# A change to a kernel

A Trainium2 kernel in raw Bass. Each change is traced through the code before it is run; then its result is given, and at the end why.

## The inputs

From the reference program:

~~~python
kernel_name = 'mk_conv_seq_d2_conv_nhwc192_r4_908793'
~~~

The reference program's inputs, by name, type and shape:

~~~text
x: float32 [32, 56, 56, 48]
L0_conv_W1: float32 [16, 48]
L0_conv_b1: float32 [16]
L0_conv_W2: float32 [16, 16]
L0_conv_b2: float32 [16]
L0_conv_mask_token: float32 [8, 16]
L0_conv_Wh: float32 [2304, 16]
L0_conv_bh: float32 [2304]
L0_conv_Wd: float32 [16, 48]
L0_conv_bd: float32 [16]
L0_conv_Wu: float32 [48, 16]
L0_conv_bu: float32 [48]
L1_conv_ln1_g: float32 [48]
L1_conv_ln1_b: float32 [48]
L1_conv_w_qkv: float32 [48, 144]
L1_conv_b_qkv: float32 [144]
L1_conv_bias_table: float32 [169, 6]
L1_conv_w_proj: float32 [48, 48]
L1_conv_b_proj: float32 [48]
L1_conv_ln2_g: float32 [48]
L1_conv_ln2_b: float32 [48]
L1_conv_w_ffn1: float32 [3, 3, 48, 192]
L1_conv_bn1_scale: float32 [192]
L1_conv_bn1_shift: float32 [192]
L1_conv_w_ffn2: float32 [1, 1, 192, 48]
L1_conv_bn2_scale: float32 [48]
L1_conv_bn2_shift: float32 [48]
~~~

## The kernel

This version passes the check below. Parts that the changes do not touch are left out, as marked.

~~~python
from contextlib import ExitStack
import numpy as np
import concourse.bass as bass
from concourse import mybir
F32 = mybir.dt.float32
F32R = mybir.dt.float32r
ALU = mybir.AluOpType
ACT = mybir.ActivationFunctionType
AX = mybir.AxisListType
B, H, W, C = 32, 56, 56, 48
D, M = 16, 8
WS, SHIFT, HEADS = 7, 3, 6
HD = C // HEADS
HID = 4 * C
HA, HB = 128, HID - 128
N = WS * WS
NWC = W // WS
# ... lines 18 to 30 left out
BO = 64
PP = BO + C
T2 = WS * W
RC = H // WS
CHUNKS = RC * B // 2
QP = BO + N
VW = 2 * HD + 2
HN = HEADS * N
DUOS = NWC // 2
YW = W + 2
TY = WS * YW
# ... lines 42 to 63 left out
PACK2 = Pack({
    "wq": (PP, PP), "wk": (PP, PP), "wv": (PP, 2 * C), "wvd": (PP, PP), "wp": (PP, PP),
    "g1": (PP, 1), "be1": (PP, 1), "bq": (PP, 1), "bk": (PP, 1), "bv": (PP, 1), "bp": (PP, 1),
    "g2": (PP, 1), "be2": (PP, 1), "rel": (QP, HN), "masked": (QP, 4 * N),
    "center": (PP, PP), "sum": (PP, PP), "head": (PP, HEADS), "eps": (PP, 1),
    "couple": (2 * N, 2), "own": (2 * N, 2 * HD), "ident": (QP, QP), "pick": (QP, 2 * N),
# ... lines 70 to 74 left out
def layer0(nc, x, pack, x1s):
    ctx = ExitStack()
    with ctx:
        def sb(name, shape, dtype=F32):
            return ctx.enter_context(nc.sbuf_tensor(name, shape, dtype))
        def sem(name):
            return ctx.enter_context(nc.semaphore(name))
# ... lines 82 to 104 left out
        ps = [ctx.enter_context(nc.psum_tensor(f"pa{i}", [128, 512], F32)) for i in range(8)]
# ... lines 106 to 120 left out
        def w(name):
            return PACK1.at(cw, name)
# ... lines 123 to 126 left out
        block = ctx.enter_context(nc.Block())
        @block.sync
        def _(sp):
# ... lines 130 to 134 left out
            def store(k, g):
                wrap = SHIFT * W
                for start, end, chunks in ((0, 3, 3), (3, 5, 5), (5, RC - 1, C1)):
                    sp.wait_ge(x1_done, (g * C1 + chunks) * PAIRS + 1)
                    for p in range(PAIRS):
                        pair = g * PAIRS + p
                        sp.dma_start(x1s[start:end, pair, :, :].rearrange("n c t -> c n t"),
                                     xt[k][:, p, wrap + start * T2:wrap + end * T2].rearrange(
                                         "c (n t) -> c n t", n=end - start)).then_inc(x_out[k], 16)
                        if start == 0:
                            sp.dma_start(x1s[RC - 1, pair, :, T2 - wrap:T2], xt[k][:, p, 0:wrap]).then_inc(x_out[k], 16)
                        if end == RC - 1:
                            sp.dma_start(x1s[RC - 1, pair, :, 0:T2 - wrap], xt[k][:, p, wrap + end * T2:HW]).then_inc(x_out[k], 16)
# ... lines 148 to 173 left out
        def _(pe):
            pe.wait_ge(weights_in, 16)
            pe.wait_ge(wu_set, 1)
            with pe.Fori(0, GROUPS // 2) as gg:
                for k in range(2):
                    g = gg * 2 + k
                    pe.wait_ge(x_in[k], gg * (PAIRS * 16) + PAIRS * 16)
                    for c in range(C1 + 2):
                        if c == FIRST:
                            pe.wait_ge(x_rest_in[k], gg * (PAIRS * 16) + PAIRS * 16)
                        if c < C1:
                            if c == 1:
                                pe.wait_ge(x1_done, g * (C1 * PAIRS) + 1)
                            for p in range(PAIRS):
                                if c >= 2 and p % 2 == 0:
                                    pe.wait_ge(relu_done, (g * C1 + c - 2) * 2 + p // 2 + 1)
                                mm = pe.matmul(ps[2 * (c % 2) + p // 2][64 * (p % 2):64 * (p % 2) + 64, 0:T1],
                                               w("w1d"), xt[k][:, p, cols(c)], start=True, stop=True)
                                if p % 2 == 1:
                                    mm.then_inc(in_mm, 1)
# ... lines 194 to 220 left out
                    for c in range(C1 + 1):
                        if c < C1:
                            if c >= 2:
                                pe.wait_ge(gelu_done, g * C1 + c - 1)
                            for i, (weights, image) in enumerate(((cwt_hi, down_hi), (cwt_hi, down_lo), (cwt_lo, down_hi))):
                                if c == 0 and i == 2:
                                    pe.wait_ge(cwt_set, g + 1)
                                for t in range(TAPS):
                                    mm = pe.matmul(ps[c % 2][:, 0:T1], weights[:, t, :, :].rearrange("q i c -> q (i c)"),
                                                   image[:, c * R1 + t // 3:c * R1 + t // 3 + R1, t % 3:t % 3 + W],
                                                   start=i == 0 and t == 0, stop=i == 2 and t == TAPS - 1)
                            mm.then_inc(conv_done, 1)
                        if c >= 1:
                            pe.wait_ge(conv_split, g * C1 + c)
                            for p in range(PAIRS):
# ... lines 236 to 238 left out
                                for i, (weights, image) in enumerate(((wu_hi, conv_hi), (wu_lo, conv_hi), (wu_hi, conv_lo))):
                                    mm = pe.matmul(ps[2 + p][0:P1, 0:T1], weights[:, rows], image[:, (c - 1) % 2, :],
                                                   start=i == 0, stop=i == 2)
                                mm.then_inc(up_done, 1)
        @block.scalar
        def _(act):
            act.wait_ge(weights_in, 16)
            act.wait_ge(pad_zero, 1)
            with act.Fori(0, GROUPS // 2) as gg:
                for k in range(2):
                    g = gg * 2 + k
                    for c in range(C1 + 1):
                        if c < C1:
                            if c >= 2:
                                act.wait_ge(down_split, g * C1 + c - 1)
                            for q in range(2):
                                act.wait_ge(in_mm, (g * C1 + c) * 2 + q + 1)
                                for i in range(2):
                                    rows = slice(64 * q + 32 * i, 64 * q + 32 * i + 32)
                                    ins = act.activation(mid[rows, c % 2, :], ps[2 * (c % 2) + q][64 * i + 32:64 * i + 64, 0:T1],
                                                         ACT.Gelu_apprx_sigmoid, bias=w("bd")[rows, :])
                                ins.then_inc(down_done, 1)
                            act.wait_ge(down_done, (g * C1 + c) * 2 + 2)
                            act.activation(down_hi[:, 1 + c * R1:1 + (c + 1) * R1, 1:1 + W],
                                           mid[:, c % 2, :].rearrange("q (r n) -> q r n", r=R1), ACT.Copy).then_inc(down_hi_set, 1)
                        if c >= 1:
                            act.wait_ge(w2_done, g * C1 + c)
                            act.activation(feat[:, cols(c - 1)], ps[4 + (c - 1) % 2][:, 0:T1], ACT.Identity,
                                           bias=w("b2")).then_inc(feat_done, 1)
                    act.wait_ge(nmax_done, g + 1)
                    act.activation(mask[:, :], mask[:, :], ACT.Exp, bias=nmax[:, :],
                                   accum_out=lsum[:, :]).then_inc(exp_done, 1)
                    for c in range(C1):
# ... lines 272 to 276 left out
                        act.activation(conv_hi[:, c % 2, :], mid[:, c % 2, :], ACT.Copy).then_inc(conv_hi_set, 1)
        @block.vector
        def _(dve):
# ... lines 280 to 284 left out
            with dve.Fori(0, GROUPS // 2) as gg:
                for k in range(2):
                    g = gg * 2 + k
                    for c in range(C1 + 2):
                        if c < C1:
                            if c >= 2:
                                dve.wait_ge(w2_done, g * C1 + c - 1)
                            for q in range(2):
                                dve.wait_ge(down_done, (g * C1 + c) * 2 + q + 1)
                                for i in range(2):
                                    rows = slice(64 * q + 32 * i, 64 * q + 32 * i + 32)
                                    ins = dve.tensor_scalar(hidden[rows, c % 2, :], ps[2 * (c % 2) + q][64 * i:64 * i + 32, 0:T1],
                                                            w("b1")[rows, :], 0.0, op0=ALU.add, op1=ALU.max)
                                ins.then_inc(relu_done, 1)
# ... lines 299 to 311 left out
                    for c in range(C1):
# ... lines 313 to 315 left out
                        dve.tensor_tensor_reduce(out=hidden[:, c % 2, :], in0=ps[6 + c % 2][:, 0:T1], in1=feat[:, cols(c)],
                                                 scale=1.0, scalar=0.0, op0=ALU.mult, op1=ALU.add,
# ... lines 318 to 323 left out
                    for s in range(2):
                        dve.tensor_tensor(mrep[:, s, :, :], ps[4][:, 0:GI].unsqueeze(2).to_broadcast([128, GI, D]),
                                          ci[:, s, :].unsqueeze(1).to_broadcast([128, GI, D]),
# ... lines 327 to 333 left out
                    for i in range(GI):
                        ins = dve.tensor_scalar(cwt_hi[:, :, i, :], cw_hi[:, :, :], image[:, i:i + 1], None, op0=ALU.mult)
                    ins.then_inc(cwt_hi_set, 1)
                    dve.wait_ge(cw_lo_set, g + 1)
                    for i in range(GI):
                        ins = dve.tensor_scalar(cwt_lo[:, :, i, :], cw_lo[:, :, :], image[:, i:i + 1], None, op0=ALU.mult)
                    ins.then_inc(cwt_set, 1)
                    for c in range(C1):
                        for p in range(PAIRS):
                            dve.wait_ge(up_done, (g * C1 + c) * PAIRS + p + 1)
                            dve.scalar_tensor_tensor(out=xt[k][:, p, cols(c)], in0=ps[2 + p][0:P1, 0:T1],
                                                     scalar=w("bu"), in1=xt[k][:, p, cols(c)],
                                                     op0=ALU.add, op1=ALU.add).then_inc(x1_done, 1)
def attention(nc, x1s, pack, x2s, ys):
    ctx = ExitStack()
    with ctx:
        def sb(name, shape, dtype=F32):
            return ctx.enter_context(nc.sbuf_tensor(name, shape, dtype))
        def sem(name):
            return ctx.enter_context(nc.semaphore(name))
        cw = sb("cw2", [128, PACK2.width])
        wqs, wks, wvs = sb("wqs", [PP, PP]), sb("wks", [PP, PP]), sb("wvs", [PP, 2 * C])
        bqs, bks, bvs, bps = sb("bqs", [PP, 1]), sb("bks", [PP, 1]), sb("bvs", [PP, 1]), sb("bps", [PP, 1])
        bias = sb("bias", [QP, 2, 2, HN])
        xin = [sb(f"xin{a}", [PP, WS, XP]) for a in range(2)]
        xres = [sb(f"xres{a}", [PP, WS, W]) for a in range(2)]
        xc = sb("xc", [PP, T2])
        sum_r = sb("sum_r", [PP, PP], F32R)
        sq = sb("sq", [PP, T2])
        sq_hi, sq_lo = sb("sq_hi", [PP, T2], F32R), sb("sq_lo", [PP, T2], F32R)
        sq2_hi, sq2_lo = sb("sq2_hi", [PP, T2], F32R), sb("sq2_lo", [PP, T2], F32R)
        lnv = sb("lnv", [PP, T2])
        rstd = sb("rstd", [PP, T2])
        h = sb("h", [PP, NWC, 2, N])
        ks = sb("ks", [PP, NWC, N])
        q = [sb(f"q{a}", [PP, NWC, N]) for a in range(2)]
        kex = [sb(f"kex{a}", [PP, NWC, HEADS, N]) for a in range(2)]
        vs = [sb(f"vs{a}", [2 * N, NWC * 2 * (HEADS // 2), VW]) for a in range(2)]
        s_sb = [sb(f"s{i}", [QP, 2, HN]) for i in range(2)]
        mx = [sb(f"mx{i}", [QP, 2, HEADS]) for i in range(2)]
        pt = [sb(f"pt{d}", [2 * N, 2, HEADS // 2, 2, N]) for d in range(DUOS)]
        rden = [sb(f"rden{half}", [QP, 4 * HEADS]) for half in range(2)]
        on = [sb(f"on{a}", [QP, NWC, C]) for a in range(2)]
        ot = sb("ot", [PP, WS, W])
# ... lines 378 to 387 stand in the diff
            sem("folded"), sem("bias_mm"), sem("biases"), sem("bp_mm"), sem("tables"), sem("pad_set"))
        sum_set = sem("sum_set")
        sq_split, sq2_split = sem("sq_split"), sem("sq2_split")
        x_in = [sem(f"at_x_in{a}") for a in range(2)]
        x2_out = [sem(f"x2_out{a}") for a in range(2)]
        y_out = [sem(f"y_out{a}") for a in range(2)]
        xres_in = [sem(f"xres_in{a}") for a in range(2)]
        wrapped = sem("wrapped")
        center_mm, xc_copied, squared, var_mm, ln_done, rstd_done, h_done, h_twice = (
            sem("center_mm"), sem("xc_copied"), sem("squared"), sem("var_mm"), sem("ln_done"), sem("rstd_done"), sem("h_done"),
            sem("h_twice"))
        q_mm, q_set, k_mm, k_set, v_mm, v_set, kex_set = (
            sem("q_mm"), sem("q_set"), sem("k_mm"), sem("k_set"), sem("v_mm"), sem("v_set"), sem("kex_set"))
        rden_set, o_set, ot_mm, ot_set, proj_mm, x2_set = (
            sem("rden_set"), sem("o_set"), sem("ot_mm"), sem("ot_set"), sem("proj_mm"), sem("x2_set"))
        center2_mm, xc2_copied, squared2, var2_mm, ln2_done, rstd2_done, ymul_done, y_set = (
            sem("center2_mm"), sem("xc2_copied"), sem("squared2"), sem("var2_mm"), sem("ln2_done"), sem("rstd2_done"),
            sem("ymul_done"), sem("y_set"))
        s_mm, s_biased, max_done, shifted, pool_shifted, exp_done, t_mm, pt_set, pv_mm = (
            sem("s_mm"), sem("s_biased"), sem("max_done"), sem("shifted"), sem("pool_shifted"), sem("exp_done"), sem("t_mm"),
            sem("pt_set"), sem("pv_mm"))
        def w(name):
            return PACK2.at(cw, name)
        pairs = B // 2
        def each_chunk(body):
# ... lines 413 to 416 left out
            for low, start, end in ((0, 1, split), (1, split, last)):
                with body.engine.Fori(start, end) as m:
                    body(m * 2, m, 0, low)
                    body(m * 2 + 1, m, 1, low)
            body(CHUNKS - 2, last, 0, 1)
            body(CHUNKS - 1, last, 1, 1)
        def at_edges(n):
            if isinstance(n, int):
                return n >= 2, n >= 1, n + 1 < CHUNKS, n + 2 < CHUNKS
            return True, True, True, True
        def by_head(tile):
            return tile[:, :, :].rearrange("q i (h k) -> q (i h) k", h=HEADS)
        def windows(ap):
            return ap.rearrange("c (r w k) -> c w r k", r=WS, w=NWC)
        block = ctx.enter_context(nc.Block())
        @block.sync
        def _(sp):
            sp.dma_start(cw[:, :], pack).then_inc(weights_in, 16)
            def load(n, a):
                for i in range(2):
                    sp.dma_start(xin[a][BO * i:BO * i + C, :, 0:W],
                                 x1s[n, C * i:C * i + C, :].rearrange("c (r n) -> c r n", r=WS)).then_inc(x_in[a], 16)
            def store(n, a):
                sp.wait_ge(x2_set, n + 1)
                sp.wait_ge(y_set, n + 1)
                for i in range(2):
                    sp.dma_start(x2s[n, C * i:C * i + C, :].rearrange("c (r n) -> c r n", r=WS),
                                 xo[a][BO * i:BO * i + C, :, :]).then_inc(x2_out[a], 16)
                    sp.dma_start(ys[n, C * i:C * i + C, :].rearrange("c (r n) -> c r n", r=WS),
                                 y[a][BO * i:BO * i + C, :, :]).then_inc(y_out[a], 16)
# ... lines 447 to 449 left out
            def load_residual(n, a):
                if at_edges(n)[0]:
                    sp.wait_ge(x2_set, n - 1)
                for i in range(2):
                    sp.dma_start(xres[a][BO * i:BO * i + C, :, :],
                                 x1s[n, C * i:C * i + C, :].rearrange("c (r n) -> c r n", r=WS)).then_inc(xres_in[a], 16)
# ... lines 456 to 477 left out
        def _(pool):
            for a in range(2):
                ins = pool.memset(xin[a][:, :, :], 0.0)
            ins.then_inc(xin_zeroed, 1)
            for a in range(2):
                pool.memset(xres[a][:, :, :], 0.0)
                ins = pool.memset(y[a][:, :, :], 0.0)
            ins.then_inc(zeroed, 1)
            pool.wait_ge(weights_in, 16)
            for a in range(2):
                ins = pool.tensor_copy(vs[a][:, :, 2 * HD:VW],
                                       w("couple").unsqueeze(1).to_broadcast([2 * N, NWC * 2 * (HEADS // 2), 2]))
            ins.then_inc(vones_set, 1)
# ... lines 491 to 493 left out
            def split_squares2(n):
                pool.wait_ge(squared2, n + 1)
                pool.tensor_tensor(sq2_lo[:, :], sq2[:, :], sq2_hi[:, :], ALU.subtract).then_inc(sq2_split, 1)
            def before_twice(n):
                pool.wait_ge(h_done, n + 1)
                if at_edges(n)[1]:
# ... lines 500 to 502 left out
            def shift(n):
                pool.wait_ge(max_done, n * DUOS + 2)
                pool.tensor_tensor(by_head(s_sb[1]), by_head(s_sb[1]),
                                   mx[1][:, :, :].rearrange("q i h -> q (i h)").unsqueeze(2).to_broadcast([QP, 2 * HEADS, N]),
                                   ALU.subtract).then_inc(pool_shifted, 1)
            def keys(n, a):
                pool.wait_ge(k_set, n + 1)
                if at_edges(n)[0]:
                    pool.wait_ge(s_mm, n * DUOS - DUOS)
                for win in range(NWC):
                    ins = pool.tensor_tensor(kex[a][:, win, :, :],
                                             ks[:, win, :].unsqueeze(1).to_broadcast([PP, HEADS, N]),
                                             w("head").unsqueeze(2).to_broadcast([PP, HEADS, N]), ALU.mult)
                    if win % 2 == 1:
                        ins.then_inc(kex_set, 1)
            def normalize2(n, m, a):
                pool.wait_ge(rstd2_done, n + 1)
                if at_edges(n)[0]:
                    pool.wait_ge(y_out[a], m * 32)
                pool.tensor_tensor(y[a][:, :, 1:1 + W], xc2[:, :].rearrange("c (r n) -> c r n", r=WS),
                                   rstd2[:, :].rearrange("c (r n) -> c r n", r=WS), ALU.mult).then_inc(ymul_done, 1)
            def body(n, m, a, low):
                before2, before, after, after2 = at_edges(n)
# ... lines 526 to 531 left out
                    before_twice(n + 1)
                if before2:
                    normalize2(n - 2, m - 1, a)
                if after:
                    twice()
                    keys(n + 1, 1 - a)
            split_squares(0)
            before_twice(0)
            twice()
            keys(0, 0)
            body.engine = pool
            each_chunk(body)
            last = CHUNKS // 2 - 1
            split_squares2(CHUNKS - 2)
            normalize2(CHUNKS - 2, last, 0)
            split_squares2(CHUNKS - 1)
            normalize2(CHUNKS - 1, last, 1)
        @block.tensor
        def _(pe):
            pe.wait_ge(weights_in, 16)
            for i, name in enumerate(("wq", "wk", "wvd")):
                mm = pe.matmul(ps_m[0][0:PP, i:i + 1], w(name), w("be1"), start=True, stop=True)
            mm.then_inc(bias_mm, 1)
            pe.wait_ge(biases, 3)
# ... lines 556 to 563 stand in the diff
                pe.wait_ge(kex_set, n * DUOS + d + 1)
                if not isinstance(n, int) or n * DUOS + d >= 1:
                    pe.wait_ge(s_biased, n * DUOS + d)
                pe.nop(nofuse=True)
# ... lines 568 to 574 stand in the diff
                t = n * DUOS + d
                pe.wait_ge(exp_done, t + 1)
                if not isinstance(n, int) or t >= 1:
                    pe.wait_ge(pt_set, t)
                for i in range(2):
                    for j in range(HEADS // 2):
                        part = slice(j * 2 * N, (j + 1) * 2 * N)
                        mm = pe.transpose(ps_t[0:2 * N, i, j * 2 * BO:j * 2 * BO + QP], s_sb[d % 2][:, i, part], w("ident"))
                mm.then_inc(t_mm, 1)
            def values(n, half, a):
                pe.wait_ge(pt_set, n * DUOS + 2 * half + 2)
                if half == 0:
                    pe.wait_ge(v_set, n * 2 + 2)
                if not isinstance(n, int) or n * 2 + half >= 1:
                    pe.wait_ge(o_set, n * 2 + half)
                for i in range(4):
                    win = 4 * half + i
                    for j in range(HEADS // 2):
                        for img in range(2):
                            block = (win * 2 + img) * (HEADS // 2) + j
                            mm = pe.matmul(ps_o[BO * img:BO * img + N, (i * (HEADS // 2) + j) * VW:(i * (HEADS // 2) + j + 1) * VW],
                                           pt[win // 2][:, img, j, win % 2, :], vs[a][:, block, :], start=True, stop=True)
# ... lines 597 to 607 stand in the diff
                pe.matmul(ps_m[bank][0:PP, 0:T2], lhs, rhs, start=True, stop=True).then_inc(signal, 1)
            def sum_squares(bank, hi, lo, signal):
                pe.matmul(ps_m[bank][0:PP, 0:T2], sum_r[:, :], hi[:, :], start=True, stop=False)
                pe.matmul(ps_m[bank][0:PP, 0:T2], sum_r[:, :], lo[:, :], start=False, stop=True).then_inc(signal, 1)
            def center(n, a):
                pe.wait_ge(wrapped, n + 1)
                misc(0, w("center"), xin[a][:, :, SHIFT:XP], center_mm)
            def variance(n):
                pe.wait_ge(sq_split, n + 1)
                sum_squares(0, sq_hi, sq_lo, var_mm)
            def queries(n):
                pe.wait_ge(h_done, n + 1)
                misc(1, wqs[:, :], h[:, :, 0, :], q_mm)
            def keys(n):
                misc(0, wks[:, :], h[:, :, 0, :], k_mm)
            def value_rows(n, half):
                if half == 0:
                    pe.wait_ge(h_twice, n + 1)
                    pe.wait_ge(q_set, n + 1)
                else:
                    pe.wait_ge(k_set, n + 1)
                for i in range(4):
                    win = 4 * half + i
                    mm = pe.matmul(ps_m[1 - half][0:2 * N, i * 2 * C:(i + 1) * 2 * C],
                                   h[:, win, :, :].rearrange("c i k -> c (i k)"), wvs[:, :], start=True, stop=True)
# ... lines 633 to 645 stand in the diff
                pe.wait_ge(v_set, n * 2 + 2)
                if after:
                    center(n + 1, 1 - a)
                if before:
                    transposes(n - 1, 3)
                if before2:
                    center2(n - 2, a)
                scores(n, 1, a)
                if before:
                    values(n - 1, 1, 1 - a)
                if after:
                    variance(n + 1)
                transposes(n, 0)
# ... lines 659 to 665 stand in the diff
                transposes(n, 1)
                scores(n, 3, a)
                if after:
                    keys(n + 1)
                    value_rows(n + 1, 0)
                values(n, 0, a)
                if before:
                    outputs(n - 1, 1 - a)
                if after:
                    value_rows(n + 1, 1)
                transposes(n, 2)
                if before:
                    project(n - 1)
            pe.wait_ge(biases, 4)
            pe.wait_ge(sum_set, 1)
            pe.wait_ge(o_rows_set, 1)
            center(0, 0)
            variance(0)
            queries(0)
            pe.wait_ge(ln_done, 1)
            keys(0)
            pe.wait_ge(vones_set, 1)
            value_rows(0, 0)
            value_rows(0, 1)
            body.engine = pe
            each_chunk(body)
            n = CHUNKS - 1
            center2(n - 1, 0)
# ... lines 694 to 700 stand in the diff
            variance2(n)
        @block.scalar
        def _(act):
            act.preload_act_table_set("natural_log_exp_and_others")
            def wrap(n, m, a):
                act.wait_ge(x_in[a], m * 32 + 32)
                act.activation(xin[a][:, :, W:XP], xin[a][:, :, 0:SHIFT], ACT.Copy).then_inc(wrapped, 1)
            def centered(n):
                act.wait_ge(center_mm, n + 1)
                if at_edges(n)[1]:
                    act.wait_ge(h_done, n)
                act.activation(xc[:, :], ps_m[0][0:PP, 0:T2], ACT.Copy).then_inc(xc_copied, 1)
            def squares():
                act.activation(sq[:, :], ps_m[0][0:PP, 0:T2], ACT.Square)
                act.activation(sq_hi[:, :], ps_m[0][0:PP, 0:T2], ACT.Square).then_inc(squared, 1)
            def ln(n):
                act.wait_ge(var_mm, n + 1)
                act.activation(lnv[:, :], ps_m[0][0:PP, 0:T2], ACT.Ln, bias=w("eps"), scale=1 / C).then_inc(ln_done, 1)
            def rsqrt(n):
                act.wait_ge(ln_done, n + 1)
                act.activation(rstd[:, :], lnv[:, :], ACT.Exp, scale=-0.5).then_inc(rstd_done, 1)
            def queries(n, a):
                act.wait_ge(q_mm, n + 1)
                if at_edges(n)[0]:
                    act.wait_ge(s_mm, n * DUOS - DUOS)
                act.activation(q[a][:, :, :], ps_m[1][0:PP, 0:T2].rearrange("c (w k) -> c w k", w=NWC),
                               ACT.Identity, bias=bqs[:, :]).then_inc(q_set, 1)
            def keys(n):
                act.wait_ge(k_mm, n + 1)
                if at_edges(n)[1]:
                    act.wait_ge(kex_set, n * DUOS)
                act.activation(ks[:, :, :], ps_m[0][0:PP, 0:T2].rearrange("c (w k) -> c w k", w=NWC),
                               ACT.Identity, bias=bks[:, :]).then_inc(k_set, 1)
            def outputs(n):
                act.wait_ge(ot_mm, n + 1)
# ... lines 736 to 742 stand in the diff
                else:
                    act.wait_ge(shifted, n * (DUOS - 1) + (1, 0, 2, 3)[d])
                act.activation(s_sb[d % 2][:, :, :], s_sb[d % 2][:, :, :], ACT.Exp).then_inc(exp_done, 1)
            def transposed(n, d):
                t = n * DUOS + d
                act.wait_ge(t_mm, t + 1)
                if at_edges(n)[1]:
                    act.wait_ge(pv_mm, n * 2 + d // 2 - 1)
                act.activation(pt[d][:, :, :, :, :].rearrange("q i j u n -> q i (j u) n"),
                               ps_t[0:2 * N, :, 0:HEADS * BO].rearrange("q i (g n) -> q i g n", n=BO)[:, :, :, 0:N],
                               ACT.Copy).then_inc(pt_set, 1)
            def centered2(n):
# ... lines 755 to 766 stand in the diff
                    act.wait_ge(ymul_done, n)
                act.activation(rstd2[:, :], lnv2[:, :], ACT.Exp, scale=-0.5).then_inc(rstd2_done, 1)
            def y_affine(n, a):
                act.wait_ge(ymul_done, n + 1)
                act.activation(y[a][:, :, 1:1 + W], y[a][:, :, 1:1 + W], ACT.Identity, bias=w("be2"),
                               scale=w("g2")).then_inc(y_set, 1)
            def body(n, m, a, low):
                before2, before, after, after2 = at_edges(n)
                if before:
                    transposed(n - 1, 2)
                    exps(n - 1, 3)
                if after:
                    centered(n + 1)
                if before:
                    transposed(n - 1, 3)
                if after:
                    squares()
                exps(n, 0)
                if before2:
                    centered2(n - 2)
                if after:
                    ln(n + 1)
                transposed(n, 0)
# ... lines 790 to 809 left out
            act.wait_ge(zeroed, 1)
            act.wait_ge(xin_zeroed, 1)
            wrap(0, 0, 0)
            wrap(1, 0, 1)
            centered(0)
            squares()
            ln(0)
            rsqrt(0)
            queries(0, 0)
            keys(0)
            body.engine = act
            each_chunk(body)
            n = CHUNKS - 1
            transposed(n, 2)
            exps(n, 3)
            centered2(n - 1)
            transposed(n, 3)
            ln2(n - 1)
            rsqrt2(n - 1)
            outputs(n)
            y_affine(n - 1, 0)
            centered2(n)
            ln2(n)
            rsqrt2(n)
# ... lines 834 to 841 stand in the diff
            dve.tensor_scalar(wqs[:, :], w("wq"), w("g1"), SCALE, op0=ALU.mult, op1=ALU.mult).then_inc(folded, 1)
            dve.tensor_scalar(wks[:, :], w("wk"), w("g1"), None, op0=ALU.mult).then_inc(folded, 1)
            dve.tensor_scalar(wvs[:, :], w("wv"), w("g1"), None, op0=ALU.mult).then_inc(folded, 1)
            masked = w("masked").rearrange("q (s k) -> q s k", s=4)
            for s in range(4):
                dve.tensor_tensor(bias[:, s // 2, s % 2, :].rearrange("q (h k) -> q h k", h=HEADS),
                                  w("rel").rearrange("q (h k) -> q h k", h=HEADS),
                                  masked[:, s, :].unsqueeze(1).to_broadcast([QP, HEADS, N]), ALU.add).then_inc(tables, 1)
            dve.wait_ge(bias_mm, 1)
            dve.tensor_scalar(bqs[:, :], ps_m[0][0:PP, 0:1], w("bq"), SCALE, op0=ALU.add, op1=ALU.mult).then_inc(biases, 1)
            dve.tensor_scalar(bks[:, :], ps_m[0][0:PP, 1:2], w("bk"), None, op0=ALU.add).then_inc(biases, 1)
            dve.tensor_scalar(bvs[:, :], ps_m[0][0:PP, 2:3], w("bv"), None, op0=ALU.add).then_inc(biases, 1)
            dve.wait_ge(bp_mm, 1)
            dve.tensor_scalar(bps[:, :], ps_m[0][0:PP, 3:4], w("bp"), None, op0=ALU.add).then_inc(biases, 1)
            dve.wait_ge(biases, 4)
            dve.wait_ge(tables, 4)
            dve.wait_ge(zeroed, 1)
            dve.engine_nop().then_inc(pad_set, 1)
# ... lines 860 to 873 stand in the diff
                s4 = by_head(s_sb[i])
                dve.wait_ge(s_biased, t + 1)
                mxi = mx[i][:, :, :].rearrange("q i h -> q (i h)")
                if d == 3:
                    dve.wait_ge(pool_shifted, n + 1)
                dve.tensor_reduce(mxi, s4, AX.X, ALU.max).then_inc(max_done, 1)
                if d == 1:
                    return
                dve.wait_ge(max_done, t + 1)
                dve.tensor_tensor(s4, s4, mxi.unsqueeze(2).to_broadcast([QP, 2 * HEADS, N]),
                                  ALU.subtract).then_inc(shifted, 1)
            def normalize(n):
                dve.wait_ge(rstd_done, n + 1)
                if at_edges(n)[1]:
                    dve.wait_ge(v_mm, n * 2)
                dve.tensor_tensor(h[:, :, 0, :].rearrange("c w (r k) -> c w r k", r=WS), windows(xc[:, :]), windows(rstd[:, :]),
                                  ALU.mult).then_inc(h_done, 1)
            def outputs(n, half, a):
                part = ps_o[0:QP, 0:4 * (HEADS // 2) * VW].rearrange("q (g v) -> q g v", v=VW)
                dve.wait_ge(pv_mm, n * 2 + half + 1)
                if at_edges(n)[1]:
                    dve.wait_ge(o_set, n * 2 + half - 1)
                dve.reciprocal(rden[half][:, :].rearrange("q (g i) -> q g i", i=2), part[:, :, 2 * HD:VW]).then_inc(rden_set, 1)
                dve.wait_ge(rden_set, n * 2 + half + 1)
                if half == 0 and at_edges(n)[0]:
                    dve.wait_ge(ot_mm, n - 1)
                dve.tensor_tensor(on[a][:, 4 * half:4 * half + 4, :].rearrange("q w (j i d) -> q (w j) i d", j=HEADS // 2, i=2),
                                  part[:, :, 0:2 * HD].rearrange("q g (i d) -> q g i d", i=2),
                                  rden[half][:, :].rearrange("q (g i) -> q g i", i=2).unsqueeze(3).to_broadcast(
                                      [QP, 4 * (HEADS // 2), 2, HD]), ALU.mult).then_inc(o_set, 1)
            def residual(n, m, a):
                dve.wait_ge(proj_mm, n + 1)
# ... lines 906 to 912 stand in the diff
                dve.scalar_tensor_tensor(out=xo[a][:, :, 0:SHIFT], in0=rolled[:, :, cut:W], scalar=bps[:, 0:1],
                                         in1=xres[a][:, :, 0:SHIFT], op0=ALU.add, op1=ALU.add).then_inc(x2_set, 1)
            def value_rows(n, half, a):
                dve.wait_ge(v_mm, n * 2 + half + 1)
                if half == 0 and at_edges(n)[0]:
                    dve.wait_ge(pv_mm, n * 2 - 2)
                blocks = 4 * 2 * (HEADS // 2)
                dve.tensor_tensor(vs[a][:, half * blocks:(half + 1) * blocks, 0:2 * HD],
                                  ps_m[1 - half][0:2 * N, 0:4 * 2 * C].rearrange("q (g c) -> q g c", g=blocks),
                                  w("own").unsqueeze(1).to_broadcast([2 * N, blocks, 2 * HD]), ALU.mult).then_inc(v_set, 1)
            def body(n, m, a, low):
                before2, before, after, _ = at_edges(n)
                for d in range(2):
                    add_tables(n, d, low)
                    shift(n, d)
                if before:
                    outputs(n - 1, 1, 1 - a)
                if after:
                    normalize(n + 1)
                add_tables(n, 2, low)
                shift(n, 2)
                add_tables(n, 3, low)
                if after:
# ... lines 936 to 951 left out
def feed_forward(nc, x2s, ys, pack, out):
    ctx = ExitStack()
    with ctx:
        def sb(name, shape, dtype=F32):
            return ctx.enter_context(nc.sbuf_tensor(name, shape, dtype))
        def sem(name):
            return ctx.enter_context(nc.semaphore(name))
# ... lines 959 to 966 left out
        yb = [sb(f"yb{a}", [BO, H * YW]) for a in range(2)]
# ... lines 968 to 974 left out
        ps_a = [ctx.enter_context(nc.psum_tensor(f"ps_a{i}", [128, 512], F32)) for i in range(4)]
        ps_b = [ctx.enter_context(nc.psum_tensor(f"ps_b{i}", [128, 512], F32)) for i in range(2)]
        ps_f = [ctx.enter_context(nc.psum_tensor(f"ps_f{i}", [128, 512], F32)) for i in range(2)]
# ... lines 978 to 989 left out
        def w(name):
            return PACK3.at(cw, name)
        def started(t, n):
            return not isinstance(t, int) or t >= n
# ... lines 994 to 1000 left out
        block = ctx.enter_context(nc.Block())
        @block.sync
        def _(sp):
            sp.dma_start(cw[:, :], pack).then_inc(weights_in, 16)
            def load_rows(pair, a, tile, first, channels, shift, move, signal):
                count = channels.stop - channels.start
                src = ys[:, pair, a * C + channels.start:a * C + channels.stop, :]
                mid = (RC - 1) * WS
# ... lines 1009 to 1011 left out
                low = H - SHIFT - mid - (1 if shift == 0 else 0)
                to += mid * YW
                sp.dma_start(tile[first:first + count, to:to + low * YW], src[RC - 1, :, 0:low * YW]).then_inc(signal, 16)
# ... lines 1015 to 1026 left out
            def load_x(pair, a):
                src = x2s[:, pair, a * C:(a + 1) * C, :]
                mid, edge = (RC - 1) * T2, SHIFT * W
                sp.dma_start(xr[a][:, edge:edge + mid].rearrange("c (n t) -> c n t", n=RC - 1),
                             src[0:RC - 1, :, :].rearrange("n c t -> c n t")).then_inc(x2_in[a], 16)
                sp.dma_start(xr[a][:, edge + mid:HW], src[RC - 1, :, 0:T2 - edge]).then_inc(x2_in[a], 16)
                sp.dma_start(xr[a][:, 0:edge], src[RC - 1, :, T2 - edge:T2]).then_inc(x2_in[a], 16)
# ... lines 1034 to 1060 left out
        def _(pool):
            for a in range(2):
                for row in (0, H - 1):
                    ins = pool.memset(ya[a][:, row * YW:(row + 1) * YW], 0.0)
            ins.then_inc(ya_zeroed, 1)
# ... lines 1066 to 1088 left out
        def _(pe):
            def pixels(tile, c, kw):
                return tile.rearrange("q (r n) -> q r n", r=H)[:, c * R1:(c + 1) * R1, kw:kw + W]
            def convolve_b(m, t, T):
                for i in range(2):
                    a = (T + i) // C1 % 2
                    if i == 0 or (T + i) % C1 == 0:
                        loads = (m * LOOP + (T + i) // C1) // 2 + 1 if isinstance(m, int) else m * (LOOP // 2) + (T + i) // C1 // 2 + 1
# ... lines 1097 to 1102 left out
                for tap in range(4):
                    for i in range(2):
                        a, c = (T + i) // C1 % 2, (T + i) % C1
                        bank = ps_b[pair % 2][HB * i:HB * i + HB, 0:T1]
                        if tap < 3:
                            mm = pe.matmul(bank, by_column[:, tap, HA:HID], pixels(ya[a][:, :], c, tap), start=tap == 0, stop=False)
                        else:
                            mm = pe.matmul(bank, w("wb")[0:C, HA:HID], pixels(yb[a][0:C, :], c, 0), start=False, stop=True)
                mm.then_inc(b_mm, 1)
# ... lines 1112 to 1146 left out
        def _(act):
            def hidden_a(t, T):
# ... lines 1149 to 1151 left out
                act.activation(hid_a[:, T % 2, :], ps_a[T % 4][:, 0:T1], ACT.Gelu, bias=w("t1a"), scale=w("s1a")).then_inc(gelu_a_done, 1)
# ... lines 1153 to 1155 left out
                act.activation(hid_a_hi[:, T % 4, :], hid_a[:, T % 2, :], ACT.Copy).then_inc(a_hi_set, 1)
            def gelu_b(m, t, T):
# ... lines 1158 to 1161 left out
                act.activation(hid_b[:, pair % 2, :], ps_b[pair % 2][:, 0:T1], ACT.Gelu, bias=w("t1b"),
                               scale=w("s1b")).then_inc(gelu_b_done, 1)
            def hidden_b(m, t, T):
# ... lines 1165 to 1168 left out
                act.activation(hid_b_sp[half, T % 4, :], hid_b[half, T // 2 % 2, :], ACT.Copy).then_inc(b_hi_set, 1)
            def add_shift(m, T):
# ... lines 1171 to 1175 left out
                act.activation(xr[a][:, cols], xr[a][:, cols], ACT.Identity, bias=w("t2")).then_inc(shift_added, 1)
# ... lines 1177 to 1189 left out
        def _(dve):
            for a in range(2):
                dve.memset(yb[a][:, (H - 1) * YW - 2:], 0.0)
                ins = dve.memset(yb[a][BO // 2:BO, 0:(H - 1) * YW - 2], 0.0)
            ins.then_inc(yb_zeroed, 1)
            dve.memset(wf_a[:, C:BO].bitcast(F32), 0.0)
            dve.memset(wf_b[:, C:BO].bitcast(F32), 0.0)
            dve.wait_ge(weights_in, 16)
            by_column = w("wa").rearrange("q (k m) -> q k m", k=3)
            pairs = ((wa_hi[:, :, :], wa_lo[:, :, :], by_column[:, :, 0:HA]),
                     (wb_hi[:, :], wb_lo[:, :], w("wb")[:, 0:HA]),
                     (wf_a[:, 0:C], wf_a[:, BO:PP], w("wfa")),
                     (wf_b[:, 0:C], wf_b[:, BO:PP], w("wfb")))
# ... lines 1203 to 1207 left out
            def split(m, t, T):
# ... lines 1209 to 1217 left out
                dve.tensor_copy(yb_sp[0:BO, px], yb[a][:, px]).then_inc(yb_hi_set, 1)
                dve.wait_ge(yb_hi_set, t + 1)
                dve.tensor_tensor(yb_sp[BO:PP, px], yb[a][0:C, px], yb_sp[0:C, px], ALU.subtract).then_inc(y_b_set, 1)
# ... lines 1221 to 1228 left out
            def add_result(t, T):
# ... lines 1230 to 1233 left out
                dve.scalar_tensor_tensor(out=xr[a][:, cols], in0=ps_f[T % 2][0:C, 0:T1], scalar=w("s2"),
                                         in1=xr[a][:, cols], op0=ALU.mult, op1=ALU.add).then_inc(f_half_added, 1)
                dve.wait_ge(f_half_added, t + 1)
                dve.scalar_tensor_tensor(out=xr[a][:, cols], in0=ps_f[T % 2][BO:PP, 0:T1], scalar=w("s2"),
                                         in1=xr[a][:, cols], op0=ALU.mult, op1=ALU.add).then_inc(result, 1)
# ... lines 1239 to 1254 left out
def program(nc, x, pack1, pack2, pack3, out):
    scratch = (RC, B // 2, 2 * C, T2)
# ... lines 1257 to 1289 left out
def both(v):
    out = np.zeros((PP,) + v.shape[1:], np.float32)
    out[0:C] = v
    out[BO:PP] = v
    return out
def diagonal(v):
    out = np.zeros((PP, PP), np.float32)
    out[0:C, 0:C] = v
    out[BO:PP, BO:PP] = v
    return out
def packed_attention(ln1_g, ln1_b, w_qkv, b_qkv, bias_table, w_proj, b_proj, ln2_g, ln2_b):
    r, c = (v.reshape(-1) for v in np.meshgrid(np.arange(WS), np.arange(WS), indexing="ij"))
    place = (r[:, None] - r[None, :] + WS - 1) * (2 * WS - 1) + (c[:, None] - c[None, :] + WS - 1)
    rel = bias_table[place].transpose(0, 2, 1)
    cut = WS - SHIFT
    row_cut = (r[:, None] < cut) != (r[None, :] < cut)
    col_cut = (c[:, None] < cut) != (c[None, :] < cut)
    none = np.zeros((N, N), bool)
    masked = np.zeros((QP, 4, N), np.float32)
    masked[0:N] = np.stack([none, none, row_cut, row_cut], 1) * np.float32(-100.0)
    masked[BO:QP] = np.stack([none, col_cut, row_cut, row_cut | col_cut], 1) * np.float32(-100.0)
    rels = np.zeros((QP, HEADS, N), np.float32)
    rels[0:N] = rels[BO:QP] = rel
    wv = np.zeros((PP, 2 * C), np.float32)
    wv[0:C, 0:C] = w_qkv[:, 2 * C:]
    wv[BO:PP, C:] = w_qkv[:, 2 * C:]
    head = np.kron(np.eye(HEADS), np.ones((HD, 1)))
    pick = np.zeros((QP, 2 * N), np.float32)
    pick[0:N, 0:N] = np.eye(N)
    pick[BO:QP, N:] = np.eye(N)
    third = [slice(i * C, (i + 1) * C) for i in range(3)]
    return PACK2.filled({
        "wq": diagonal(w_qkv[:, third[0]]), "wk": diagonal(w_qkv[:, third[1]]), "wv": wv,
        "wvd": diagonal(w_qkv[:, third[2]]), "wp": diagonal(w_proj),
# ... lines 1324 to 1326 left out
        "center": diagonal(np.eye(C) - 1 / C), "sum": diagonal(np.ones((C, C))),
        "head": both(head), "eps": np.full(PP, EPS, np.float32), "couple": np.kron(np.eye(2), np.ones((N, 1))),
        "own": np.kron(np.eye(2), np.ones((N, HD))), "ident": np.eye(QP), "pick": pick,
# ... lines 1330 to 1361 left out
~~~

## The check

Each version is built for the chip and then run in the instruction-level simulator with its race detector on. The run must end, and the outputs must be finite and agree with the reference within bounds. A version can fail by a data race, a semaphore race, a deadlock, NaN or inf, wrong values, a read of memory that it has not written, or a refusal by the build. The simulator fills memory that was never written with NaN and refuses most reads of bytes that still belong to an earlier tile. The race detector takes semaphore waits and drains, with what follows from them, as order. Queue order serves between TensorE's matmuls and transposes, except in the row-tile case below; on another engine it does not order a compute instruction's write after an earlier compute instruction's read, whatever the distance. It also counts as data races, when nothing orders them, two engines on one PSUM bank and 32-partition quadrant, reads included; two matmuls from different row tiles of one tiling mode into one bank and quadrant; and two Pool instructions in which different Q7 cores both read or both write the same 16 partitions, the cores being counted from each operand's start partition. A wait on an engine's compute instruction covers its earlier compute instructions. Most reads of SBUF or PSUM bytes last written under another tensor's name are refused, padding included.

## Change 1, to the kernel above

~~~diff
--- before.py
+++ after.py
@@ -378,10 +378,10 @@
         xo = [sb(f"xo{a}", [PP, WS, W]) for a in range(2)]
         xc2, sq2, lnv2, rstd2 = sb("xc2", [PP, T2]), sb("sq2", [PP, T2]), sb("lnv2", [PP, T2]), sb("rstd2", [PP, T2])
         y = [sb(f"y{a}", [PP, WS, YW]) for a in range(2)]
-        ps_s = [ctx.enter_context(nc.psum_tensor(f"ps_s{i}", [128, 512], F32)) for i in range(3)]
+        ps_s = ctx.enter_context(nc.psum_tensor("ps_s", [128, 2, 512], F32))
         ps_t = ctx.enter_context(nc.psum_tensor("ps_t", [128, 2, 512], F32))
         ps_o = ctx.enter_context(nc.psum_tensor("ps_o", [128, 512], F32))
-        ps_m = [ctx.enter_context(nc.psum_tensor(f"ps_m{i}", [128, 512], F32)) for i in range(2)]
+        ps_m = [ctx.enter_context(nc.psum_tensor(f"ps_m{i}", [128, 512], F32)) for i in range(3)]
         weights_in, xin_zeroed, zeroed, vones_set = sem("at_weights_in"), sem("xin_zeroed"), sem("at_zeroed"), sem("vones_set")
         o_rows_set = sem("o_rows_set")
         folded, bias_mm, biases, bp_mm, tables, pad_set = (
@@ -556,8 +556,6 @@
             pe.matmul(ps_m[0][0:PP, 3:4], w("wp"), bvs[:, :], start=True, stop=True).then_inc(bp_mm, 1)
             pe.wait_ge(pad_set, 1)
             pe.wait_ge(folded, 3)
-            def score_bank(d, img):
-                return ps_s[(2 * d + img) % 3]
             def scores(n, d, a):
                 if d == 0:
                     pe.wait_ge(q_set, n + 1)
@@ -568,7 +566,7 @@
                 for u in range(2):
                     for img in range(2):
                         win, group = 2 * d + u, slice(BO * img, BO * img + C)
-                        mm = pe.matmul(score_bank(d, img)[BO * u:BO * u + N, 0:HN], q[a][group, win, :],
+                        mm = pe.matmul(ps_s[BO * u:BO * u + N, img, 0:HN], q[a][group, win, :],
                                        kex[a][group, win, :, :].rearrange("c h k -> c (h k)"), start=True, stop=True)
                 mm.then_inc(s_mm, 1)
             def transposes(n, d):
@@ -597,11 +595,11 @@
                 mm.then_inc(pv_mm, 1)
             def outputs(n, a):
                 pe.wait_ge(o_set, n * 2 + 2)
-                if at_edges(n + 1)[2]:
-                    pe.wait_ge(v_set, n * 2 + 5)
+                if at_edges(n)[1]:
+                    pe.wait_ge(ln2_done, n)
                 for win in range(NWC):
                     for img in range(2):
-                        mm = pe.matmul(ps_m[1][BO * img:BO * img + C, win * N:(win + 1) * N], on[a][:, win, :],
+                        mm = pe.matmul(ps_m[2][BO * img:BO * img + C, win * N:(win + 1) * N], on[a][:, win, :],
                                        w("pick")[:, img * N:(img + 1) * N], start=True, stop=True)
                 mm.then_inc(ot_mm, 1)
             def misc(bank, lhs, rhs, signal):
@@ -633,13 +631,13 @@
                 mm.then_inc(v_mm, 1)
             def project(n):
                 pe.wait_ge(ot_set, n + 1)
-                misc(1, w("wp"), ot[:, :, :], proj_mm)
+                misc(2, w("wp"), ot[:, :, :], proj_mm)
             def center2(n, a):
                 pe.wait_ge(x2_set, n + 1)
-                misc(1, w("center"), xo[a][:, :, :], center2_mm)
+                misc(2, w("center"), xo[a][:, :, :], center2_mm)
             def variance2(n):
                 pe.wait_ge(sq2_split, n + 1)
-                sum_squares(1, sq2_hi, sq2_lo, var2_mm)
+                sum_squares(2, sq2_hi, sq2_lo, var2_mm)
             def body(n, m, a, low):
                 before2, before, after, _ = at_edges(n)
                 scores(n, 0, a)
@@ -659,7 +657,6 @@
                 scores(n, 2, a)
                 if before2:
                     variance2(n - 2)
-                    pe.wait_ge(ln2_done, n - 1)
                 if after:
                     pe.wait_ge(ln_done, n + 2)
                     queries(n + 1)
@@ -694,7 +691,6 @@
             transposes(n, 3)
             variance2(n - 1)
             values(n, 1, 1)
-            pe.wait_ge(ln2_done, n)
             outputs(n, 1)
             project(n)
             center2(n, 1)
@@ -736,7 +732,7 @@
                 if at_edges(n)[1]:
                     act.wait_ge(proj_mm, n)
                 act.activation(ot[:, :, :].rearrange("c r (w k) -> c w r k", w=NWC),
-                               ps_m[1][0:PP, 0:T2].rearrange("c (w r k) -> c w r k", w=NWC, r=WS), ACT.Copy).then_inc(ot_set, 1)
+                               ps_m[2][0:PP, 0:T2].rearrange("c (w r k) -> c w r k", w=NWC, r=WS), ACT.Copy).then_inc(ot_set, 1)
             def exps(n, d):
                 if d == 1:
                     act.wait_ge(pool_shifted, n + 1)
@@ -755,12 +751,12 @@
                 act.wait_ge(center2_mm, n + 1)
                 if at_edges(n)[1]:
                     act.wait_ge(ymul_done, n)
-                act.activation(xc2[:, :], ps_m[1][0:PP, 0:T2], ACT.Copy).then_inc(xc2_copied, 1)
-                act.activation(sq2[:, :], ps_m[1][0:PP, 0:T2], ACT.Square)
-                act.activation(sq2_hi[:, :], ps_m[1][0:PP, 0:T2], ACT.Square).then_inc(squared2, 1)
+                act.activation(xc2[:, :], ps_m[2][0:PP, 0:T2], ACT.Copy).then_inc(xc2_copied, 1)
+                act.activation(sq2[:, :], ps_m[2][0:PP, 0:T2], ACT.Square)
+                act.activation(sq2_hi[:, :], ps_m[2][0:PP, 0:T2], ACT.Square).then_inc(squared2, 1)
             def ln2(n):
                 act.wait_ge(var2_mm, n + 1)
-                act.activation(lnv2[:, :], ps_m[1][0:PP, 0:T2], ACT.Ln, bias=w("eps"), scale=1 / C).then_inc(ln2_done, 1)
+                act.activation(lnv2[:, :], ps_m[2][0:PP, 0:T2], ACT.Ln, bias=w("eps"), scale=1 / C).then_inc(ln2_done, 1)
             def rsqrt2(n):
                 act.wait_ge(ln2_done, n + 1)
                 if at_edges(n)[1]:
@@ -834,8 +830,7 @@
             y_affine(n, 1)
         @block.vector
         def _(dve):
-            for i in range(3):
-                dve.memset(ps_s[i][BO // 2:BO, :], 0.0)
+            dve.memset(ps_s[BO // 2:BO, :, :], 0.0)
             dve.memset(ps_o[BO // 2:BO, :], 1.0).then_inc(o_rows_set, 1)
             dve.wait_ge(weights_in, 16)
             dve.tensor_copy(sum_r[:, :], w("sum")).then_inc(sum_set, 1)
@@ -860,14 +855,12 @@
             def add_tables(n, d, low):
                 t = n * DUOS + d
                 i = d % 2
-                for k in range(2):
-                    if k == 0:
-                        dve.wait_ge(s_mm, t + 1)
-                    if k == 0 and (not isinstance(n, int) or t >= 2):
-                        dve.wait_ge(t_mm, t - 1)
-                    ins = dve.tensor_tensor(s_sb[i][:, k, :], ps_s[(2 * d + k) % 3][0:QP, 0:HN],
-                                      bias[:, low, int(d == DUOS - 1), :], ALU.add)
-                ins.then_inc(s_biased, 1)
+                dve.wait_ge(s_mm, t + 1)
+                if not isinstance(n, int) or t >= 2:
+                    dve.wait_ge(t_mm, t - 1)
+                dve.tensor_tensor(s_sb[i][:, :, :], ps_s[0:QP, :, 0:HN],
+                                  bias[:, low, int(d == DUOS - 1), :].unsqueeze(1).to_broadcast([QP, 2, HN]),
+                                  ALU.add).then_inc(s_biased, 1)
             def shift(n, d):
                 t = n * DUOS + d
                 i = d % 2
@@ -906,7 +899,7 @@
                 dve.wait_ge(xres_in[a], m * 32 + 32)
                 if at_edges(n)[0]:
                     dve.wait_ge(x2_out[a], m * 32)
-                rolled = ps_m[1][0:PP, 0:T2].rearrange("c (r n) -> c r n", r=WS)
+                rolled = ps_m[2][0:PP, 0:T2].rearrange("c (r n) -> c r n", r=WS)
                 cut = W - SHIFT
                 dve.scalar_tensor_tensor(out=xo[a][:, :, SHIFT:W], in0=rolled[:, :, 0:cut], scalar=bps[:, 0:1],
                                          in1=xres[a][:, :, SHIFT:W], op0=ALU.add, op1=ALU.add)
~~~

### Trace

1. Hunks in order.
- H1: `ps_s` goes from three one-bank tensors to one `[128, 2, 512]` tensor; `ps_m` grows from 2 to 3 banks.
- H2: `score_bank` is removed.
- H3: the score matmuls write `ps_s[BO*u:BO*u+N, img, 0:HN]`.
- H4: PE `outputs` drops `wait_ge(v_set, n*2+5)`, gains `wait_ge(ln2_done, n)` for n ≥ 1, and writes `ps_m[2]`.
- H5: `project`, `center2` and `variance2` move to bank 2.
- H6: `wait_ge(ln2_done, n-1)` leaves the PE body.
- H7: `wait_ge(ln2_done, n)` leaves the PE tail.
- H8: ACT `outputs` reads `ps_m[2]`.
- H9: `centered2` and `ln2` read `ps_m[2]`.
- H10: one memset covers `ps_s[32:64, :, :]`.
- H11: `add_tables` becomes one `tensor_tensor` over both banks.
- H12: DVE `residual` reads `ps_m[2]`.

2. Space. Banks: `ps_s` 2, `ps_t` 2, `ps_o` 1, `ps_m` 3, in all 8, the limit. N = 49, HN = 294, T2 = 392, QP = 113, PP = 112, DUOS = 4, CHUNKS = 128. Each score matmul writes 294 fp32 columns inside one bank.

3. Row tiles in `scores`. `group` is partitions 0:48 for img 0 and 64:112 for img 1, two different row tiles. The Trainium skill, "PSUM — Partial Sum Buffer", warns that two row tiles writing one bank and quadrant collide. Within one call img 0 writes bank 0 and img 1 bank 1, for both u. Across calls the mapping is now fixed, so each bank only ever receives one row tile. No collision arises.

4. Overwrite of `ps_s`. `scores(n, d)` now reuses both banks of the previous duo. Does it wait for that duo's read? `pe.wait_ge(s_biased, n * DUOS + d)` does. Trip t = 0: no wait, `s_mm` reaches 1, `add_tables` waits for 1 and raises `s_biased` to 1. t = 1 waits for 1, t = 4 (n = 1, d = 0) for 4, t = 511 for 511. Each count is the `add_tables` of t−1, the only reader. The increment still comes once per duo, so `shift`'s wait for `t + 1` holds.

5. H10 and H11 operands. The read spans rows 0:113, columns 0:294 of both banks. The matmuls write rows 0:49 and 64:113; the memset writes rows 32:64 of both banks under the name `ps_s`. It precedes the `ps_o` memset, whose `o_rows_set` the PE awaits before `center(0, 0)`, and a wait covers the engine's earlier instructions. `dve.wait_ge(s_mm, t + 1)` then orders the read behind both. There is one PSUM input. Its middle dimension is a step of 512 elements within the tensor's 1024-element row, the form ACT uses to read `ps_t`. Shapes are [113, 2, 294] on all three operands. Both waits of the old loop are kept.

6. First reads of `ps_m[2]`. The first writer is `outputs(0)` in body 1: rows 0:48 and 64:112, columns 0:392 (8 × 49). ACT `outputs` then reads `ps_m[2][0:PP, 0:T2]`, rows 0:112. Who has written rows 48:64? Before the change the bank was `ps_m[1]`, and `queries(0)` wrote it with `misc(1, wqs, ...)` over `[0:PP, 0:T2]` in the prologue. Now the writers of bank 2 are these:
- `outputs`: `on[a][:, win, :]` has C = 48 columns, so 48 output rows per image. The Trainium skill, "PSUM — Partial Sum Buffer", states that inactive partitions of a written quadrant keep their data.
- `project(0)`: waits on `ot_set` ≥ 1, which comes from the ACT read in question.
- `center2(0)`: first runs in body 2 under `before2` and waits on `x2_set` ≥ 1, which follows `proj_mm`.
- `variance2(0)`: body 2 as well.

The DVE prologue memsets only `ps_s` and `ps_o`; the bias matmuls go to `ps_m[0]`. GpSimd has no PSUM access. So the first ACT `outputs(0)` reads rows 48:64 of a bank in which no printed instruction has written them under `ps_m2`. Either they were never written, or they hold bytes of an earlier tensor such as layer0's `pa` banks, which took all 8 banks. The allocation order places `ps_m2` in the last bank, and DVE reads `ps[6 + c % 2][:, 0:T1]` in layer0 over 128 rows, so those rows were written there under another name. The check refuses such a read. Should it pass as NaN fill, rows 48:64 of `ot` would carry NaN into `project`, where zero weights times NaN spread it. ACT body lines 790 to 809, which hold the call, are left out; the `ot_set` wait in `project(n - 1)` shows that the call exists.

7. Order on bank 2, steady state, PE order per body n: `center2(n-2)`, `variance2(n-2)`, `outputs(n-1)`, `project(n-1)`.
- `center2(n-2)` after DVE's read of `project(n-2)`: `x2_set` ≥ n−1.
- `variance2(n-2)` after the three `centered2` reads: `sq2_split` follows `squared2`, on the last of them.
- `outputs(n-1)` after `ln2(n-2)`: the new wait is `ln2_done` ≥ n−1. Body 2 waits for 1, the tail's `outputs(127)` for 127, equal to the removed H7 wait.
- `project(n-1)` after ACT's copy: `ot_set` ≥ n.

Every reuse has its wait.

8. Removed waits and bank 1. It now serves `queries` and `value_rows(·, 0)`. `queries(n+1)` overwrites what DVE `value_rows(n, 0)` read; `pe.wait_ge(v_set, n * 2 + 2)` stands earlier in the body. `value_rows(n+1, 0)` waits on `q_set`. The dropped `v_set` ≥ 2n+5 guarded `outputs` against DVE's read of bank 1, which it no longer writes. The dropped `ln2_done` wait guarded `queries` against `ln2`, which now reads bank 2. Neither is missed on PSUM.

9. Deadlock. The `ln2_done` wait sits later in PE order than before with the same value, and one wait is gone. No new cycle forms.

10. Weighing. Space, shapes, row tiles and reuse order close. The one fault is step 6, certain on every schedule: the first ACT `outputs` reads rows 48:64 of `ps_m[2]`, which nothing wrote under that name. The forecast is a refused read in body 1; NaN is the lesser alternative if the bytes count as plain unwritten fill.

Verdict before the run: it reads memory that it has not written, or goes out of bounds (chance of passing: 4 in 100).

### Result

The version read memory that it had not written, or went out of bounds.

~~~text
RuntimeError: Attempt to read data for psum tensor ps_m2 (id: 14) accessed memory that's potentially conflicting with
  - pa7 (line 105, 
~~~

## Trying a fix

Step 6 found this fault: `ps_m2` (id 14) is the new `ps_m[2]`, and `pa7` (line 105, where the message is cut) is layer0's tensor, last to write rows 48:64. The repair must write those rows under `ps_m2` before `o_rows_set`.

~~~diff
--- before.py
+++ after.py
@@ -832,4 +832,5 @@
         def _(dve):
             dve.memset(ps_s[BO // 2:BO, :, :], 0.0)
+            dve.memset(ps_m[2][BO // 2:BO, :], 0.0)
             dve.memset(ps_o[BO // 2:BO, :], 1.0).then_inc(o_rows_set, 1)
             dve.wait_ge(weights_in, 16)
~~~

The memset gives rows 32:64 of `ps_m[2]` finite bytes under the right name. It precedes the `o_rows_set` increment, which PE awaits before any write to that bank, and `ot_mm` carries the order to ACT. `outputs(0)` overwrites rows 32:48; rows 48:64 stay zero until `project(0)`. No count or bank changes. The remaining risk is a second fault hidden by the early stop, perhaps in the removed waits; the recount in steps 7 and 8 holds. Chance of passing: 90 in 100.

The patched version passed the check.

The pass confirms that writing rows 48:64 under `ps_m2` removes the refused read, and the removed waits raised no race in the simulator; the patched version was not run on a chip. The patch cures the fault and gives up no part of the change. The cause's "must write those rows under `ps_m2` before `o_rows_set`" is too strict: any write of finite values to rows 48:64, columns 0:392, ordered before ACT's first read would do, as long as it leaves what `outputs(0)` writes intact, such as a full-height matmul in PE's prologue.

## Why change 1 failed

The check's rule decides: most reads of bytes last written under another tensor's name are refused, and this one was. As far as it is printed, the message names the tensors, not the instruction or the rows. By the printed code the reader is ACT `outputs(0)`: every other printed reader of `ps_m[2]` comes after `project(0)`, which fills rows 0:112. In the passing kernel the same read was of `ps_m[1]`, which the prologue's `queries(0)` had filled over `[0:PP, 0:T2]`.

On a chip (not run) the stale rows would meet zero rows of `diagonal(w_proj)`, harmless if finite; what `pa7` last held there comes from left-out lines, so harm is not settled.

The trace in hindsight. Step 6 decided it, with the real cause. The result settles that step's open choice: the read was refused rather than taken as NaN fill. Step 6 rested on left-out lines in at least two places: the ACT call of `outputs` in the body, and the layer0 writer of the last bank, inferred from DVE's read of `ps[6 + c % 2]`. Its placing of `ps_m2` on the last bank was inferred from allocation order, and the message agrees with it. The trace named no second fault; the patched version's pass in the simulator agrees with steps 3, 4, 5, 7, 8 and 9.

To carry over. When a group of instructions moves to a new tensor, such as a PSUM bank, find the first reads of that tensor and compare their partitions and columns with what has been written under the new name by then. Gap rows between packed blocks may have been filled on the old bank only by a full-height matmul that stayed behind.
